# A change to a kernel

A Trainium2 kernel in raw Bass. Each change is traced through the code before it is run; then its result is given, and at the end why.

## The inputs

From the reference program:

~~~python
kernel_name = 'mk_xattn_ffn_d2_seqx_r8_f35d84'
~~~

The reference program's inputs, by name, type and shape:

~~~text
x: float32 [32, 128, 128]
ctx_1024: float32 [32, 77, 128]
L0_xattn_Wq: float32 [128, 128]
L0_xattn_bq: float32 [128]
L0_xattn_Wk: float32 [128, 128]
L0_xattn_bk: float32 [128]
L0_xattn_Wv: float32 [128, 128]
L0_xattn_bv: float32 [128]
L0_xattn_Wo: float32 [128, 128]
L0_xattn_bo: float32 [128]
L0_ffn_Wg: float32 [128, 16]
L0_ffn_w1: float32 [16, 128, 512]
L0_ffn_w2: float32 [16, 512, 128]
L1_ffn_W_up: float32 [512, 128]
L1_ffn_W_down: float32 [128, 512]
L1_ffn_W_q: float32 [512, 128]
L1_ffn_keys: float32 [4, 64, 2, 64]
L1_ffn_down_embed: float32 [512, 128]
L1_ffn_up_embed: float32 [512, 128]
~~~

## The kernel

This version passes the check below. Parts that the changes do not touch are left out, as marked.

~~~python
from contextlib import ExitStack
import numpy as np
import concourse.bass as bass
from concourse import mybir
F32 = mybir.dt.float32
BF16 = mybir.dt.bfloat16
U32 = mybir.dt.uint32
ALU = mybir.AluOpType
ACT = mybir.ActivationFunctionType
AXX = mybir.AxisListType.X
P = 128
D = 128
NT = 32
BT = 4
TT = 2 * BT
NB = NT // BT
NI = NB // 2
TK = 77
HEADS_A = 16
DH = D // HEADS_A
KJ = TK // HEADS_A
KA = KJ * HEADS_A
NE = 16
CAP = NT * P // NE
F = 512
FC = F // P
NBUF = 4
HP = 4
NK = 64
TOP = 8
PE_N = 512
XI = PE_N // NK
LATE = 4
SUMS = TOP + (TOP - 1) * LATE
DENSE = XI * NK
WIDE = DENSE + SUMS
HD = 1
EPS = 1e-5
MASKED = -1e30
DUMP = NT * P
class Steps:
    def __init__(self, eng, sem):
        self.eng, self.sem, self.n = eng, sem, 0
    def turn(self):
        self.eng.sem_clear(self.sem)
        self.n = 0
    def mark(self, ins):
        ins.then_inc(self.sem, 1)
        self.n += 1
        return self.n
    def need(self, n):
        self.eng.wait_ge(self.sem, n)
    def __call__(self, ins):
        self.need(self.mark(ins))
def program(nc, a):
    with ExitStack() as ctx:
        def sb(name, shape, dt=F32):
            return ctx.enter_context(nc.sbuf_tensor(f"{name}_sb", shape, dt))
        def sem(name):
            return ctx.enter_context(nc.semaphore(name))
        bank = [ctx.enter_context(nc.psum_tensor(f"bank{n}", [P, 512], F32)) for n in range(8)]
        two = range(2)
# ... lines 63 to 67 left out
        before = sb("before", [P, P], BF16)
# ... lines 69 to 91 left out
        wg = sb("wg", [P, NE])
        w_up_t = sb("w_up_t", [P, F])
        w_down_t = sb("w_down_t", [P, FC, D])
        down_t = sb("down_t", [P, PE_N])
        up_e = sb("up_e", [P, FC, D])
        wq1 = sb("wq1", [P, HP, D])
        keys1 = sb("keys1", [P, HP, NK])
# ... lines 99 to 131 left out
        w1 = [sb(f"w1_{b}", [P, F]) for b in range(NBUF)]
        w2 = [sb(f"w2_{b}", [P, FC, D]) for b in range(NBUF)]
        made_row = [sb(f"made_row{p}", [P, BT], U32) for p in two]
        yg = [sb(f"yg{p}", [P, BT, D]) for p in two]
# ... lines 136 to 142 left out
        picked = [sb(f"picked{p}", [P, HP, WIDE]) for p in two]
        xt = [sb(f"xt{p}", [P, P]) for p in two]
        h1 = [sb(f"h1{p}", [P, FC, P]) for p in two]
        near = [sb(f"near{p}", [P, HP, 3 * TOP]) for p in two]
        pair = [sb(f"pair{p}", [P, HP, SUMS]) for p in two]
        best = [sb(f"best{p}", [P, HP, TOP]) for p in two]
        bexp = [sb(f"bexp{p}", [P, HP, TOP]) for p in two]
        bsum = [sb(f"bsum{p}", [P, HP]) for p in two]
        w_t = [sb(f"w_t{p}", [P, FC, P]) for p in two]
        wts_kv, wts_a, wts_d, wts_z, ctx_in = map(sem, "wts_kv wts_a wts_d wts_z ctx_in".split())
        held = sem("held")
# ... lines 154 to 171 left out
        (x2_ready, cstat2_ready, crstd2_ready, cstat3_ready, crstd3_ready, cxn_ready, cxnt_mm, cxnt_ready, csc_mm, cmax_ready, cexp_ready, cpt_mm,
         cpt_ready, co_mm, x3_ready) = map(sem, (
            "x2_ready cstat2_ready crstd2_ready cstat3_ready crstd3_ready cxn_ready cxnt_mm cxnt_ready csc_mm cmax_ready cexp_ready cpt_mm "
            "cpt_ready co_mm x3_ready").split())
        (down_mm, xt3_mm, xt3_ready, cxh_ready, sim_mm, sim_ready, score_mm, up_mm, h1_ready, near_ready, vv_ready,
         best_ready, bexp_ready, norm_ready, pp_ready, picked_ready, weighed, silu_ready, tail_ready, wt_mm,
         out_mm, x4_ready) = map(sem, (
            "down_mm xt3_mm xt3_ready cxh_ready sim_mm sim_ready score_mm up_mm h1_ready near_ready vv_ready "
            "best_ready bexp_ready norm_ready pp_ready picked_ready weighed silu_ready tail_ready wt_mm "
            "out_mm x4_ready").split())
        xt_in = [sem(f"xt_in{p}") for p in two]
        wt_ready = [sem(f"wt_ready{p}") for p in two]
        def sims(p):
            return bank[4 * p + 1][:, :].rearrange("p (s h k) -> p s h k", s=2, h=HP)
        def top_y(p):
            return sims(p)[:, 0][:, :, 0:TOP]
        def most(p):
            return sims(p)[:, 0][:, :, TOP]
        stored = [sem(f"stored{p}") for p in two]
        block = ctx.enter_context(nc.Block())
        def load_expert(eng, e, b):
            eng.dma_start(w1[b][:, :], a["w1"][bass.ds(e, 1), :, :].rearrange("o m f -> m (o f)")).then_inc(w_in[b], 16)
            eng.dma_start(w2[b][:, :, :], a["w2"][bass.ds(e, 1), :, :].rearrange("o (c f) m -> f (o c) m", c=FC)
                          ).then_inc(w_in[b], 16)
        x_rows = a["x"].rearrange("b t d -> t b d")
        out_rows = a["out"].rearrange("b t d -> t b d")
        def begin(eng, sems, by=1):
            for s in sems:
                eng.sem_inc(s, by)
        def hold(eng, s, value):
            eng.wait_ge(s, value)
            eng.sem_inc(held, 1)
        @block.sync
        def _(sp):
            begin(sp, (*x_in, *xe_in, *y_out, *xt_in), 16)
            def load_blocks(i):
                for p in two:
                    sp.wait_ge(x_in[p], 16 + 32 * i)
                    sp.dma_start(x_all[:, bass.ds(i * TT + p * BT, BT), :],
                                 x_rows[:, bass.ds(i * TT + p * BT, BT), :]).then_inc(x_in[p], 16)
                    sp.dma_start(ctx_t[:, bass.ds(i * TT + p * BT, BT), :],
                                 a["ctx_t"][:, bass.ds(i * TT + p * BT, BT), :]).then_inc(x_in[p], 16)
            load_blocks(0)
            load_blocks(1)
            sp.dma_start(wq1[:, :, :], a["w_q"].rearrange("(c q) d -> q c d", q=P)).then_inc(wts_z, 16)
            sp.dma_start(keys1[:, :, :], a["keys"]).then_inc(wts_z, 16)
            for b in range(NBUF):
                load_expert(sp, b, b)
            sp.dma_start(ctx_nat[:, :, :], a["ctx"].rearrange("b k d -> k b d")).then_inc(ctx_in, 16)
            for t, src in ((w_up_t[:, :], a["w_up_t"]), (w_down_t[:, :, :], a["w_down_t"].rearrange("(c i) d -> i c d", c=FC)),
                           (down_t[:, :], a["down_t"]), (up_e[:, :, :], a["up_e"].rearrange("(c i) d -> i c d", c=FC))):
                sp.dma_start(t, src).then_inc(wts_d, 16)
            with sp.Fori(2, NI) as i:
                load_blocks(i)
            for p in two:
                sp.wait_ge(scattered[p], 16 * BT * NI)
            def load_slots(i, b):
                sp.wait_ge(xe_in[b], 16 + 16 * i)
                sp.dma_start(xe[b][:, :, :],
                             a["slots"][bass.ds(i * NBUF * CAP + b * CAP, CAP), :].rearrange("(s p) d -> p s d", p=P)
                             ).then_inc(xe_in[b], 16)
            def experts(i, more):
                for b in range(NBUF):
                    if more:
                        sp.wait_ge(xet_mm, 1 + NBUF * i + b + 1)
                        load_slots(i + 1, b)
                    sp.wait_ge(y_ready, 1 + NBUF * i + b + 1)
                    sp.dma_start(a["made"][bass.ds(i * NBUF * CAP + b * CAP, CAP), :].rearrange("(s p) d -> p s d", p=P),
                                 ye[b % 2][:, :, :]).then_inc(y_out[b % 2], 16)
                    if more:
                        load_expert(sp, i * NBUF + NBUF + b, b)
            for b in range(NBUF):
                load_slots(0, b)
            with sp.Fori(0, NE // NBUF - 1) as i:
                experts(i, True)
            experts(NE // NBUF - 1, False)
            def load_d(i):
                for p in two:
                    sp.wait_ge(up_mm, 1 + 2 * i)
                    sp.wait_ge(xt_in[p], 16 + 16 * i)
                    sp.dma_start(xt[p][:, :], x3_t[:, bass.ds(i * 2 + p, 1), :].rearrange("d o t -> d (o t)")
                                 ).then_inc(xt_in[p], 16)
            def store_d(i):
                for p in two:
                    sp.wait_ge(x4_ready, 1 + 2 * i + p + 1)
                    sp.dma_start(out_rows[:, bass.ds(i * 2 + p, 1), :],
                                 x_all[:, bass.ds(i * 2 + p, 1), :]).then_inc(stored[p], 16)
            sp.wait_ge(xt3_ready, 1 + 2)
            load_d(0)
            load_d(1)
            sp.wait_ge(xt3_ready, 1 + NB)
            with sp.Fori(2, NT // 2) as i:
                load_d(i)
                store_d(i - 2)
            store_d(NT // 2 - 2)
            store_d(NT // 2 - 1)
            for p in two:
                sp.wait_ge(stored[p], 16 * (NT // 2))
        @block.gpsimd
        def _(pool):
# ... lines 272 to 296 left out
            def root(ready, dst, src, less_mean, bias, done):
                pool.wait_ge(*ready)
                step(pool.tensor_tensor(dst, src, minus_half[:, :], ALU.pow))
                pool.tensor_tensor(bias, less_mean, dst, ALU.mult).then_inc(done, 1)
            def roots1(i):
                root((stat1_ready, i + 1), rstd[:, :], ve[:, :], nm[:, :], nb[:, :], rstd1_ready)
            def roots2(i):
                root((stat2_ready, i + 1), rstd2[:, :], ve2[:, :], nm2[:, :], nb2[:, :], rstd2_ready)
            def scatters(j):
                hold(pool, rows_ready, j + 1)
                for p in two:
                    for t in range(BT):
                        pool.indirect_dma_start(out=a["slots"], out_offset=bass.IndirectOffsetOnAxis(
                            ap=scatter_row[:, p * BT + t:p * BT + t + 1], axis=0), in_=xh[p][:, t, :], in_offset=None
                        ).then_inc(scattered[p], 16)
            def release(j):
                for p in two:
                    pool.wait_ge(scattered[p], 16 * BT * j + 16 * BT)
                pool.sem_inc(xh_free, 1)
# ... lines 316 to 333 left out
            for p in two:
                pool.wait_ge(y_out[p], 16 + 16 * (NE // 2))
            def gathers(i, p, first=False):
                if not first:
                    pool.wait_ge(x2_ready, 2 * i + p)
                pool.tensor_copy(made_row[p][:, :], gather_row[:, bass.ds(i * TT + p * BT, BT)]).then_inc(made_row_ready, 1)
# ... lines 340 to 345 left out
            def roots_c2(i):
                root((cstat2_ready, i + 1), rstd[:, :], ve[:, :], nm[:, :], nb[:, :], crstd2_ready)
            def roots_c3(i):
                root((cstat3_ready, i + 1), rstd2[:, :], ve2[:, :], nm2[:, :], nb2[:, :], crstd3_ready)
# ... lines 350 to 363 left out
            def sums(i, p):
                pool.wait_ge(near_ready, 2 * i + p + 1)
                pool.tensor_tensor(vv[p][:, :, 0:DENSE].rearrange("p h (i j) -> p h i j", i=XI),
                                   near[p][:, :, 2 * TOP:3 * TOP].unsqueeze(3).broadcast_to([P, HP, XI, NK]),
                                   sim_y[p][:, :, :].unsqueeze(2).broadcast_to([P, HP, XI, NK]),
                                   ALU.add).then_inc(vv_ready, 1)
            def weigh(i, p):
                pool.wait_ge(pp_ready, 2 * i + p + 1)
                pool.wait_ge(picked_ready, 1 + 2 * i + p + 1)
                pool.tensor_tensor(pp[p][:, :, :], pp[p][:, :, :], picked[p][:, :, :], ALU.mult).then_inc(weighed, 1)
            with pool.Fori(0, NT // 2) as i:
# ... lines 375 to 379 left out
        def _(act):
            begin(act, (*wt_ready, at_ready, xet_ready, cpt_ready, h1_ready, xt3_ready))
            for t, name in ((wk_t, "wk_t"), (wv_t, "wv_t")):
                act.dma_start(t[:, :], a[name]).then_inc(wts_kv, 16)
# ... lines 384 to 389 left out
            def copy(done, dst, src):
                act.activation(dst, src, ACT.Copy).then_inc(done, 1)
            def normalise(i, p, dst, scale, bias, done):
                for t in range(BT):
                    ins = act.activation(dst[:, t, :], x_all[:, bass.ds(i * TT + p * BT + t, 1), :].rearrange("p o d -> p (o d)"),
                                         ACT.Identity, bias=bias[:, p * BT + t:p * BT + t + 1], scale=scale[:, p * BT + t:p * BT + t + 1])
                ins.then_inc(done, 1)
            def tokens(i):
                act.wait_ge(rstd1_ready, i + 1)
                for p in two:
                    normalise(i, p, xn[p], rstd, nb, xn_ready)
            def turn(i, j, more):
                if i is not None:
                    for p in two:
                        act.wait_ge(xnt_mm, 2 * i + p + 1)
                        copy(xnt_ready, xn_t[p][:, :, :], bank[4 * p + 2][:, :].rearrange("p (b t) -> p b t", b=BT))
                    for p in two:
                        act.wait_ge(g_mm, 2 * i + p + 1)
                        act.activation(gk[p][:, :, :], bank[4 * p + 1][:, 0:BT * KA].rearrange("p (b k) -> p b k", b=BT), ACT.Copy)
                        copy(g_ready, ck[p][:, :, :], bank[4 * p + 1][0:1, BT * KA:2 * BT * KA].rearrange("p (b k) -> p b k", b=BT))
                if j is not None:
                    act.wait_ge(xh_free, 1 + j)
                    act.wait_ge(rstd2_ready, j + 1)
                    for p in two:
                        normalise(j, p, xh[p], rstd2, nb2, xh_ready)
                if i is not None:
                    for p in two:
                        act.wait_ge(shift_ready, 2 * i + p + 1)
                        act.activation(attn[p][:, :, :], attn[p][:, :, :], ACT.Exp, scale=DH ** -0.5).then_inc(exp_ready, 1)
                if j is not None:
                    for p in two:
                        act.wait_ge(xht_mm, 2 * j + p + 1)
                        copy(xht_ready, xh_t[p], bank[4 * p + 2][:, :].rearrange("p (b t) -> p b t", b=BT))
                if i is not None:
                    for p in two:
                        act.wait_ge(at_mm, 2 * i + p + 1)
                        copy(at_ready, attn_t[p][:, :, :], bank[4 * p + 3][0:KA, :].rearrange("p (b t) -> p b t", b=BT))
                if j is not None:
                    act.wait_ge(lshift_ready, j + 1)
                    act.activation(lexp[:, :, :], lexp[:, :, :], ACT.Exp).then_inc(lexp_ready, 1)
                if more:
                    tokens(i + 1)
            tokens(0)
            turn(0, None, True)
            with act.Fori(1, NI - 1) as i:
                turn(i, i - 1, True)
            turn(NI - 1, NI - 2, False)
            turn(None, NI - 1, False)
            with act.Fori(0, NE // NBUF) as i:
                def slots_out(b):
                    act.wait_ge(h_mm, 1 + NBUF * i + max(b - 1, 0))
                    act.wait_ge(xet_mm, 1 + NBUF * i + b + 1)
                    copy(xet_ready, xe_t[b % 2][:, :], bank[b % 2][:, 0:CAP])
                def relu_lo(b):
                    act.wait_ge(y_mm, 1 + NBUF * i + max(b - 1, 0))
                    act.wait_ge(h_mm, 1 + NBUF * i + b + 1)
                    act.activation(he[b % 2][:, 0:2, :], bank[2 + 2 * (b % 2)][:, :].rearrange("p (c s) -> p c s", c=2),
                                   ACT.Relu).then_inc(h_lo, 1)
# ... lines 448 to 453 left out
            def tokens(i):
                act.wait_ge(crstd2_ready, i + 1)
                for p in two:
                    normalise(i, p, xn[p], rstd, nb, cxn_ready)
            def last_tokens_out(j):
                for p in two:
                    act.wait_ge(xt3_mm, 2 * j + p + 1)
                    copy(xt3_ready, x3_t[:, bass.ds(j * TT + p * BT, BT), :],
                         bank[4 * p][:, :].rearrange("p (b t) -> p b t", b=BT))
            def turn(i, j, more):
                if i is not None:
                    for p in two:
                        act.wait_ge(cxnt_mm, 2 * i + p + 1)
                        copy(cxnt_ready, xn_t[p][:, :, :], bank[4 * p][:, :].rearrange("p (b t) -> p b t", b=BT))
                if i is not None:
                    for p in two:
                        act.wait_ge(cmax_ready, 2 * i + p + 1)
                        for t in range(BT):
                            ins = act.activation(sc[p][:, t, :], sc[p][:, t, :], ACT.Exp, bias=cmax[p][:, t:t + 1],
                                                 accum_out=csum[p][:, t:t + 1])
                        ins.then_inc(cexp_ready, 1)
                    for p in two:
                        act.wait_ge(cpt_mm, 2 * i + p + 1)
                        copy(cpt_ready, p_t[p][:, :, :], bank[4 * p + 2][0:TK, :].rearrange("p (b t) -> p b t", b=BT))
                if more:
                    tokens(i + 1)
                if j is not None:
                    last_tokens_out(j)
            tokens(0)
            turn(0, None, True)
            with act.Fori(1, NI - 1) as i:
                turn(i, i - 1, True)
            turn(NI - 1, NI - 2, False)
            def similarities(i, p):
                act.wait_ge(sim_mm, 2 * i + p + 1)
                act.activation(first[p][:, :, 2 * TOP:3 * TOP], sims(p)[:, 0, :, NK - XI:NK], ACT.Copy)
                copy(sim_ready, sim_y[p][:, :, :], sims(p)[:, 1])
            def hidden(i, p):
                act.wait_ge(up_mm, 1 + 2 * i + p + 1)
                act.activation(h1[p][:, :, :], bank[4 * p][:, :].rearrange("p (c t) -> p c t", c=FC), ACT.Silu
                               ).then_inc(h1_ready, 1)
            def exps(i, p):
                act.wait_ge(best_ready, 1 + 2 * i + p + 1)
                act.activation(bexp[p][:, :, :], best[p][:, :, :], ACT.Exp).then_inc(bexp_ready, 1)
                act.wait_ge(vv_ready, 2 * i + p + 1)
                act.activation(pp[p][:, :, :], vv[p][:, :, :], ACT.Exp).then_inc(pp_ready, 1)
            def silus(i, p):
                act.wait_ge(norm_ready, 2 * i + p + 1)
                act.wait_ge(weighed, 2 * i + p + 1)
                for h in range(HP):
                    ins = act.activation(pp[p][:, h, :], pp[p][:, h, :], ACT.Silu, scale=bsum[p][:, h:h + 1])
                ins.then_inc(silu_ready, 1)
            def weights_out(i, p):
                act.wait_ge(wt_mm, 2 * i + p + 1)
                copy(wt_ready[p], w_t[p][:, :, :], bank[4 * p][:, :].rearrange("p (c t) -> p c t", c=FC))
            def ahead(i):
                similarities(i, 0)
                similarities(i, 1)
                hidden(i, 0)
                hidden(i, 1)
            def turn(i, j, more):
                exps(i, 0)
                if j is not None:
                    weights_out(j, 1)
                exps(i, 1)
                if more:
                    ahead(i + 1)
                silus(i, 0)
                weights_out(i, 0)
                silus(i, 1)
            ahead(0)
            last_tokens_out(NI - 1)
            turn(0, None, True)
            with act.Fori(1, NT // 2 - 1) as i:
                turn(i, i - 1, True)
            turn(NT // 2 - 1, NT // 2 - 2, False)
            weights_out(NT // 2 - 1, 1)
        @block.tensor
        def _(pe):
            begin(pe, (xet_mm, h_mm, y_mm, up_mm))
            pe.wait_ge(consts, 1)
            def keys_values(i):
                for p in two:
                    pe.wait_ge(x_in[p], 16 + 32 * i + 32)
                    if i is not FIRST:
                        pe.wait_ge(shift_ready, 2 * i - 2 + p + 1)
                    kv = bank[4 * p][:, :].rearrange("p (v b k) -> p v b k", v=2, b=BT)
                    pe.matmul(kv[:, 0], wk_t[:, :], ctx_t[:, bass.ds(i * 2 * BT + p * BT, BT), 0:KA], start=True, stop=True)
                    pe.matmul(kv[:, 1], wv_t[:, :], ctx_t[:, bass.ds(i * 2 * BT + p * BT, BT), 0:KA], start=True, stop=True).then_inc(kv_mm, 1)
            def scores(i):
                for p in two:
                    pe.wait_ge(xn_ready, 2 * i + p + 1)
                    if i is not FIRST:
                        pe.wait_ge(xnt_ready, 2 * i)
                        pe.wait_ge(loc_read, i)
                    for t in range(BT):
                        ins = pe.transpose(bank[4 * p + 2][:, t * P:(t + 1) * P], xn[p][:, t, :], ident[:, :])
                    ins.then_inc(xnt_mm, 1)
                for p in two:
                    pe.wait_ge(km_ready, 2 * i + p + 1)
                    pe.wait_ge(x1_ready, 1 + 2 * i)
                    kf = km[p][:, :, :].rearrange("p b k -> p (b k)")
                    pe.matmul(bank[4 * p + 1][:, 0:BT * KA], wq[:, :], kf, start=True, stop=True)
                    pe.matmul(bank[4 * p + 1][0:1, BT * KA:2 * BT * KA], bq[:, :], kf, start=True, stop=True).then_inc(g_mm, 1)
                for p in two:
                    pe.wait_ge(xnt_ready, 2 * i + p + 1)
                    pe.wait_ge(g_ready, 2 * i + p + 1)
                    pe.wait_ge(vm_ready, 2 * i + p + 1)
                    pe.matmul(bank[4 * p][:, 0:BT * KA], ones_row[:, :], ck[p][:, :, :].rearrange("o b k -> o (b k)"),
                              start=True, stop=False)
                    for t in range(BT):
                        ins = pe.matmul(bank[4 * p][:, t * KA:(t + 1) * KA], xn_t[p][:, t, :], gk[p][:, t, :],
                                        start=False, stop=t == BT - 1)
                    ins.then_inc(sc_mm, 1)
            def values(i):
                for p in two:
                    pe.wait_ge(vm_ready, 2 * i + p + 1)
                    pe.wait_ge(at_ready, 1 + 2 * i)
                    for t in range(BT):
                        ins = pe.matmul(bank[4 * p + 3][0:KA, t * D:(t + 1) * D], vm[p][:, t, :], wo_t[:, :], start=True, stop=True)
                    ins.then_inc(u_mm, 1)
# ... lines 575 to 581 left out
            def attention(i, p):
                pe.wait_ge(at_ready, 1 + 2 * i + p + 1)
                for t in range(BT):
                    ins = pe.matmul(bank[4 * p + 1][:, t * D:(t + 1) * D], attn_t[p][:, t, :], uv[p][:, t, :], start=True, stop=True)
                ins.then_inc(o_mm, 1)
            def tokens_t(j, last=False):
                for p in two:
                    pe.wait_ge(xh_ready, 2 * j + p + 1)
                    if last:
                        pe.wait_ge(loc_read, 1 + j)
                    else:
                        pe.wait_ge(xnt_ready, 2 * j + 4)
                    for t in range(BT):
                        ins = pe.transpose(bank[4 * p + 2][:, t * P:(t + 1) * P], xh[p][:, t, :], ident[:, :])
                    ins.then_inc(xht_mm, 1)
            def logits(j):
                pe.wait_ge(xht_ready, 2 * j + 2)
                for p in two:
                    for t in range(BT):
                        ins = pe.matmul(bank[2][:, (p * BT + t) * NE:(p * BT + t + 1) * NE], xh_t[p][:, t, :], wg[:, :],
                                        start=True, stop=True)
                ins.then_inc(lg_mm, 1)
            def places(j):
                o = bank[2][:, 256:256 + TT * NE]
                pe.wait_ge(oh_ready, j + 1)
                pe.matmul(o, before[:, :], onehot[:, :, :], start=True, stop=False)
                for t in range(TT - 1):
                    left = TT - 1 - t
                    pe.matmul(o[:, (t + 1) * NE:].rearrange("p (b e) -> p b e", b=left), ones_bf[:, :],
                              onehot[:, t:t + 1, :].broadcast_to([P, left, NE]), start=False, stop=False)
                pe.wait_ge(carry_ready, 1 + j)
                pe.matmul(o.rearrange("p (b e) -> p b e", b=TT), ones_bf[:, :],
                          carry[:, :].unsqueeze(1).broadcast_to([P, TT, NE]), start=False, stop=True).then_inc(loc_mm, 1)
            FIRST = 0
            pe.wait_ge(wts_kv, 64)
            keys_values(FIRST)
            pe.wait_ge(consts, 2)
            pe.wait_ge(wts_a, 16 * 5)
            scores(FIRST)
            values(FIRST)
            probabilities_t(FIRST)
            for p in two:
                attention(FIRST, p)
            keys_values(1)
            def turn(i, more):
                scores(i)
                tokens_t(i - 1)
                values(i)
                logits(i - 1)
                probabilities_t(i)
                attention(i, 0)
                places(i - 1)
                attention(i, 1)
                if more:
                    keys_values(i + 1)
            with pe.Fori(1, NI - 1) as i:
                turn(i, True)
            turn(NI - 1, False)
            pe.wait_ge(wts_z, 32)
            pe.wait_ge(x1_ready, 1 + NB)
# ... lines 642 to 652 left out
            with pe.Fori(0, NE // NBUF) as i:
                def slots_t(b):
                    pe.wait_ge(xe_in[b], 16 + 16 * i + 16)
                    pe.wait_ge(xet_ready, 1 + NBUF * i + max(b - 1, 0))
                    for s in two:
                        ins = pe.transpose(bank[b % 2][:, s * P:(s + 1) * P], xe[b][:, s, :], ident[:, :])
                    ins.then_inc(xet_mm, 1)
                def hidden(b):
                    pe.wait_ge(w_in[b], 32 * i + 32)
                    pe.wait_ge(xet_ready, 1 + NBUF * i + b + 1)
                    for c in range(FC):
                        ins = pe.matmul(bank[2 + 2 * (b % 2) + c // 2][:, (c % 2) * CAP:(c % 2 + 1) * CAP],
                                        w1[b][:, c * P:(c + 1) * P], xe_t[b % 2][:, :], start=True, stop=True)
                    ins.then_inc(h_mm, 1)
                def make(b):
                    pe.wait_ge(h_lo, NBUF * i + b + 1)
                    pe.wait_ge(h_hi, NBUF * i + b + 1)
                    pe.wait_ge(y_ready, 1 + NBUF * i + max(b - 1, 0))
                    for s in two:
                        for c in range(FC):
                            ins = pe.matmul(bank[6 + b % 2][:, s * D:(s + 1) * D], he[b % 2][:, c, s * P:(s + 1) * P],
                                            w2[b][:, c, :], start=c == 0, stop=c == FC - 1)
                    ins.then_inc(y_mm, 1)
                slots_t(0)
                slots_t(1)
                hidden(0)
                hidden(1)
                for b in range(2, NBUF):
                    slots_t(b)
                    make(b - 2)
                    hidden(b)
                make(NBUF - 2)
                make(NBUF - 1)
            pe.wait_ge(y_ready, 1 + NE)
            pe.wait_ge(ctx_in, 16)
            def scores(i):
                for p in two:
                    pe.wait_ge(cxn_ready, 2 * i + p + 1)
                    if i is not FIRST:
                        pe.wait_ge(xt3_ready, 2 * i - 1)
                    for t in range(BT):
                        ins = pe.transpose(bank[4 * p][:, t * P:(t + 1) * P], xn[p][:, t, :], ident[:, :])
                    ins.then_inc(cxnt_mm, 1)
                for p in two:
                    pe.wait_ge(cxnt_ready, 2 * i + p + 1)
                    for t in range(BT):
                        ins = pe.matmul(bank[4 * p + 1][:, t * TK:(t + 1) * TK], xn_t[p][:, t, :],
                                        ctx_t[:, bass.ds(i * 2 * BT + p * BT + t, 1), :].rearrange("d o k -> d (o k)"),
                                        start=True, stop=True)
                    ins.then_inc(csc_mm, 1)
            def attention(i):
# ... lines 704 to 708 left out
                for p in two:
# ... lines 710 to 715 left out
                    ins.then_inc(co_mm, 1)
            def tokens_t(j, last=False):
                for p in two:
                    pe.wait_ge(cxh_ready, 2 * j + p + 1)
                    if last:
                        pe.wait_ge(h1_ready, 1 + 2)
                    else:
                        pe.wait_ge(cxnt_ready, 2 * j + 4)
                    for t in range(BT):
                        ins = pe.transpose(bank[4 * p][:, t * P:(t + 1) * P], xh[p][:, t, :], ident[:, :])
                    ins.then_inc(xt3_mm, 1)
            scores(FIRST)
            attention(FIRST)
            with pe.Fori(1, NI) as i:
                scores(i)
                attention(i)
                tokens_t(i - 1)
            pe.wait_ge(wts_d, 64)
            def keys(i):
                for p in two:
                    pe.wait_ge(xt_in[p], 32 + 16 * i)
                    pe.wait_ge(best_ready, 1 + 2 * i - 2 + p + 1 if i is not FIRST else 1)
                    pe.matmul(bank[4 * p + 1][:, :], xt[p][:, :], z1[:, :], start=True, stop=True).then_inc(sim_mm, 1)
            def scores(i):
                for p in two:
                    pe.wait_ge(picked_ready, 1 + 2 * i - 2 + p + 1 if i is not FIRST else 1)
                    pe.matmul(bank[4 * p + 2][:, :], xt[p][:, :], down_t[:, :], start=True, stop=True).then_inc(score_mm, 1)
            def up(i):
                for p in two:
                    pe.wait_ge(h1_ready, 1 + 2 * i)
                    for c in range(FC):
                        ins = pe.matmul(bank[4 * p][:, c * P:(c + 1) * P], w_up_t[:, c * P:(c + 1) * P], xt[p][:, :],
                                        start=True, stop=True)
                    ins.then_inc(up_mm, 1)
            def down(i):
                for p in two:
                    pe.wait_ge(h1_ready, 1 + 2 * i + p + 1)
                    pe.wait_ge(x4_ready, 1 + 2 * i - 2 + p + 1 if i is not FIRST else 1)
                    for c in range(FC):
                        pe.matmul(bank[4 * p + 3][:, 0:D], h1[p][:, c, :], w_down_t[:, c, :], start=c == 0, stop=False)
            def back(j, p):
                pe.wait_ge(tail_ready, 2 * j + p + 1)
                for c in range(FC):
                    for h in range(HP):
                        n = P - 1 if c == FC - 1 and h > 0 else P
                        ins = pe.matmul(bank[4 * p][0:n, c * P:(c + 1) * P], pp[p][:, h, c * P:c * P + n], ident[:, :],
                                        is_transpose=True, start=h == 0, stop=h == HP - 1)
                ins.then_inc(wt_mm, 1)
                pe.wait_ge(wt_ready[p], 1 + j + 1)
                for c in range(FC):
                    ins = pe.matmul(bank[4 * p + 3][:, 0:D], w_t[p][:, c, :], up_e[:, c, :], start=False, stop=c == FC - 1)
                ins.then_inc(out_mm, 1)
            def ahead(i):
                keys(i)
                scores(i)
                up(i)
            def turn(i, more):
                back(i - 1, 0)
                back(i - 1, 1)
                if more:
                    keys(i + 1)
                down(i)
                if more:
                    scores(i + 1)
                    up(i + 1)
            keys(FIRST)
            scores(FIRST)
            pe.wait_ge(xt3_ready, 1 + 2 * (NI - 1))
            up(FIRST)
            tokens_t(NI - 1, last=True)
            pe.wait_ge(xt3_ready, 1 + NB)
            pe.wait_ge(x3_ready, 1 + NB)
            down(FIRST)
            ahead(1)
            with pe.Fori(1, NT // 2 - 1) as i:
                turn(i, True)
            turn(NT // 2 - 1, False)
            back(NT // 2 - 1, 0)
            back(NT // 2 - 1, 1)
        @block.vector
        def _(dve):
            begin(dve, (loc_read, x1_ready, carry_ready, y_ready, x3_ready, x4_ready, x2_ready, best_ready, picked_ready))
            step = Steps(dve, dve_steps)
            def blk(i, p):
                return bass.ds(i * 2 * BT + p * BT, BT)
            def tile(i, p, t):
                return bass.ds(i * 2 * BT + p * BT + t, 1)
            def x_tile(i, p, t):
                return x_all[:, tile(i, p, t), :].rearrange("p o d -> p (o d)")
            def statistics(i, done, mv, ve, nm):
                for p in two:
                    for t in range(BT):
                        ins = dve.bn_stats(bn[:, p * BT + t, :], x_tile(i, p, t))
                step(ins)
                for t in range(TT):
                    ins = dve.bn_aggr(mv[:, t, :], bn[:, t, :])
                step(ins)
                dve.tensor_scalar(nm[:, :], mv[:, :, 0], -1.0, None, ALU.mult)
                dve.tensor_scalar(ve[:, :], mv[:, :, 1], EPS, None, ALU.add).then_inc(done, 1)
            def statistics1(i, after=None):
                if after is not None:
                    dve.wait_ge(xn_ready, 2 * after + 2)
                for p in two:
                    hold(dve, x_in[p], 16 + 32 * i + 32)
                statistics(i, stat1_ready, mv, ve, nm)
            def keys_values(i):
                for p in two:
                    dve.wait_ge(kv_mm, 2 * i + p + 1)
                    kv = bank[4 * p][:, :].rearrange("p (v b k) -> p v b k", v=2, b=BT)
                    for v, (dst, bias, done) in enumerate(((km, bk, km_ready), (vm, bv, vm_ready))):
                        dve.scalar_tensor_tensor(out=dst[p][:, :, :], in0=kv[:, v], scalar=bias[:, 0:1],
                                                 in1=head_mask[:, :].unsqueeze(1).broadcast_to([P, BT, KA]),
                                                 op0=ALU.add, op1=ALU.mult).then_inc(done, 1)
# ... lines 829 to 870 left out
            def rows(j):
# ... lines 872 to 894 left out
                step(dve.tensor_tensor(gate[:, tiles], lsum[:, :], valid[:, :], ALU.mult))
            def turn(i, j, more):
                step.turn()
                if i is not None:
                    keys_values(i)
                if more:
                    statistics1(i + 1, after=i)
                if i is not None:
                    shift(i, 0)
                    shift(i, 1)
                    divide(i, 0)
                    divide(i, 1)
                    values(i)
                if j is not None:
                    choices(j)
                    rows(j)
                if i is not None:
                    add_attention(i)
# ... lines 913 to 929 left out
                def relu_hi(b):
                    dve.wait_ge(y_mm, 1 + NBUF * i + max(b - 1, 0))
                    dve.wait_ge(h_mm, 1 + NBUF * i + b + 1)
                    dve.tensor_scalar(he[b % 2][:, 2:4, :], bank[3 + 2 * (b % 2)][:, :].rearrange("p (c s) -> p c s", c=2),
                                      0.0, None, ALU.max).then_inc(h_hi, 1)
                def rows_out(b):
                    dve.wait_ge(y_mm, 1 + NBUF * i + b + 1)
                    dve.wait_ge(y_out[b % 2], 16 + 32 * i + 16 * (b // 2))
                    dve.tensor_copy(ye[b % 2][:, :, :], bank[6 + b % 2][:, 0:CAP].rearrange("p (s d) -> p s d", s=2)
                                    ).then_inc(y_ready, 1)
# ... lines 940 to 946 left out
            def combine(i, p):
                dve.wait_ge(gathered[p], 16 * BT * i + 16 * BT)
                for t in range(BT):
                    ins = dve.scalar_tensor_tensor(out=x_tile(i, p, t), in0=yg[p][:, t, :], scalar=gate[:, tile(i, p, t)],
                                                   in1=x_tile(i, p, t), op0=ALU.mult, op1=ALU.add)
                ins.then_inc(x2_ready, 1)
            def combined_statistics(i):
                hold(dve, x2_ready, 1 + 2 * i + 2)
                statistics(i, cstat2_ready, mv, ve, nm)
            def last_tokens(j):
                dve.wait_ge(crstd3_ready, j + 1)
                for p in two:
                    for t in range(BT):
                        n = p * BT + t
                        ins = dve.tensor_scalar(xh[p][:, t, :], x_tile(j, p, t), mv2[:, n, 0:1], rstd2[:, n:n + 1],
                                                ALU.subtract, ALU.mult)
                    ins.then_inc(cxh_ready, 1)
# ... lines 964 to 970 left out
            def add_attention(i):
# ... lines 972 to 981 left out
                statistics(i, cstat3_ready, mv2, ve2, nm2)
            def turn(i, j, more):
                step.turn()
                for p in two:
                    if more:
                        combine(i + 1, p)
                    maximum(i, p)
                if more:
                    combined_statistics(i + 1)
                if j is not None:
                    last_tokens(j)
                add_attention(i)
# ... lines 994 to 997 left out
            with dve.Fori(1, NI - 1) as i:
                turn(i, i - 1, True)
            turn(NI - 1, NI - 2, False)
            def near_tops(i, p):
                hold(dve, sim_ready, 2 * i + p + 1)
                for h in range(HP):
                    ins = dve.max(first[p][:, h, TOP:2 * TOP], sims(p)[:, 0, h, 0:NK - XI])
                step(ins)
                for h in range(HP):
                    ins = dve.max(top_y(p)[:, h, :], sims(p)[:, 1, h, :])
                for h in range(HP):
                    ins = dve.max(first[p][:, h, 0:TOP], first[p][:, h, TOP:3 * TOP])
                step(ins)
                step(dve.tensor_tensor(most(p), first[p][:, :, 0], top_y(p)[:, :, 0], ALU.add))
                dve.tensor_tensor(near[p][:, :, :], first[p][:, :, :], most(p).unsqueeze(2).broadcast_to([P, HP, 3 * TOP]),
                                  ALU.subtract).then_inc(near_ready, 1)
            def best_pairs(i, p):
                dve.wait_ge(near_ready, 2 * i + p + 1)
                top = top_y(p)
                for dst, at in ((vv[p][:, :, DENSE:WIDE], TOP), (pair[p][:, :, :], 0)):
                    dve.tensor_tensor(dst[:, :, 0:TOP], near[p][:, :, at:at + 1].broadcast_to([P, HP, TOP]), top, ALU.add)
                    ins = dve.tensor_tensor(dst[:, :, TOP:SUMS].rearrange("p h (r c) -> p h r c", c=LATE),
                                            near[p][:, :, at + 1:at + TOP].unsqueeze(3).broadcast_to([P, HP, TOP - 1, LATE]),
                                            top[:, :, 0:LATE].unsqueeze(2).broadcast_to([P, HP, TOP - 1, LATE]), ALU.add)
                step(ins)
                for h in range(HP):
                    ins = dve.max(best[p][:, h, :], pair[p][:, h, :])
                ins.then_inc(best_ready, 1)
            def pick(i, p):
                got = bank[4 * p + 2]
                dve.wait_ge(best_ready, 1 + 2 * i + p + 1)
                dve.wait_ge(vv_ready, 2 * i + p + 1)
                dve.wait_ge(score_mm, 2 * i + p + 1)
                for lo, hi, scores in ((DENSE, WIDE, got[:, PE_N - 1:PE_N].broadcast_to([P, SUMS])), (0, DENSE, got[:, :])):
                    for h in range(HP):
                        ins = dve.scalar_tensor_tensor(out=picked[p][:, h, lo:hi], in0=vv[p][:, h, lo:hi],
                                                       scalar=best[p][:, h, TOP - 1:TOP], in1=scores,
                                                       op0=ALU.is_ge, op1=ALU.mult)
                ins.then_inc(picked_ready, 1)
            def norms(i, p):
                dve.wait_ge(bexp_ready, 2 * i + p + 1)
                step(dve.tensor_reduce(bsum[p][:, :], bexp[p][:, :, :], AXX, ALU.add))
                dve.reciprocal(bsum[p][:, :], bsum[p][:, :]).then_inc(norm_ready, 1)
            def tail(j, p):
                dve.wait_ge(silu_ready, 2 * j + p + 1)
                dve.tensor_reduce(pp[p][:, 0, PE_N - 1:PE_N], pp[p][:, :, PE_N - 1:WIDE], mybir.AxisListType.XY, ALU.add
                                  ).then_inc(tail_ready, 1)
            def result(j, p):
                dve.wait_ge(out_mm, 2 * j + p + 1)
                xs = x_all[:, bass.ds(2 * j + p, 1), :].rearrange("p o d -> p (o d)")
                dve.tensor_tensor(xs, xs, bank[4 * p + 3][:, 0:D], ALU.add).then_inc(x4_ready, 1)
            def stage_c_last():
                dve.wait_ge(xt3_mm, 2 * (NI - 1))
                last_tokens(NI - 1)
            def turn(i, j, more, before_picks=None):
                step.turn()
                near_tops(i, 1)
                if j is not None:
                    tail(j, 1)
                best_pairs(i, 0)
                if before_picks is not None:
                    before_picks()
                pick(i, 0)
                if j is not None:
                    result(j, 0)
                best_pairs(i, 1)
                pick(i, 1)
                norms(i, 0)
                norms(i, 1)
                if j is not None:
                    result(j, 1)
                if more:
                    near_tops(i + 1, 0)
                tail(i, 0)
            step.turn()
            near_tops(0, 0)
            turn(0, None, True, before_picks=stage_c_last)
            with dve.Fori(1, NT // 2 - 1) as i:
                turn(i, i - 1, True)
            turn(NT // 2 - 1, NT // 2 - 2, False)
            tail(NT // 2 - 1, 1)
            result(NT // 2 - 1, 0)
            result(NT // 2 - 1, 1)
def kernel(**inputs):
    from concourse import bacc
    from concourse.bass_utils import run_bass_kernel_spmd
    i = {name: np.asarray(value) for name, value in inputs.items()}
    keys = i["L1_ffn_keys"].transpose(2, 0, 3, 1)
    keys = keys.reshape(2, HP // 2, 2 * NK, NK).reshape(HP, P, NK).transpose(1, 0, 2)
    arrays = {
        "x": i["x"], "ctx": i["ctx_1024"], "ctx_t": i["ctx_1024"].transpose(2, 0, 1),
        "wq": i["L0_xattn_Wq"], "wk_t": i["L0_xattn_Wk"].T, "wv_t": i["L0_xattn_Wv"].T, "wo_t": i["L0_xattn_Wo"].T,
        "bq": i["L0_xattn_bq"], "bk": i["L0_xattn_bk"], "bv": i["L0_xattn_bv"], "bo": i["L0_xattn_bo"],
        "wg": i["L0_ffn_Wg"], "w1": i["L0_ffn_w1"], "w2": i["L0_ffn_w2"],
        "w_up_t": i["L1_ffn_W_up"].T, "w_down_t": i["L1_ffn_W_down"].T, "w_q": i["L1_ffn_W_q"], "keys": keys,
        "down_t": i["L1_ffn_down_embed"].T, "up_e": i["L1_ffn_up_embed"],
    }
    arrays = {name: np.ascontiguousarray(value) for name, value in arrays.items()}
    nc = bacc.Bacc("TRN2", target_bir_lowering=False, num_devices=1)
    args = {name: nc.dram_tensor(name, value.shape, F32, kind="ExternalInput").ap() for name, value in arrays.items()}
    args["out"] = nc.dram_tensor("out", (NT, P, D), F32, kind="ExternalOutput").ap()
    args["slots"] = nc.dram_tensor("slots", (DUMP + NT * P, D), F32, kind="Internal").ap()
    args["made"] = nc.dram_tensor("made", (NE * CAP, D), F32, kind="Internal").ap()
# ... lines 1101 to 1103 left out
~~~

## The check

Each version is built for the chip and then run in the instruction-level simulator with its race detector on. The run must end, and the outputs must be finite and agree with the reference within bounds. A version can fail by a data race, a semaphore race, a deadlock, NaN or inf, wrong values, a read of memory that it has not written, or a refusal by the build. The simulator fills memory that was never written with NaN and refuses most reads of bytes that still belong to an earlier tile.

## Change 1, to the kernel above

~~~diff
--- before.py
+++ after.py
@@ -189,6 +189,7 @@
             return sims(p)[:, 0][:, :, TOP]
         stored = [sem(f"stored{p}") for p in two]
         block = ctx.enter_context(nc.Block())
+        FIRST = 0
         def load_expert(eng, e, b):
             eng.dma_start(w1[b][:, :], a["w1"][bass.ds(e, 1), :, :].rearrange("o m f -> m (o f)")).then_inc(w_in[b], 16)
             eng.dma_start(w2[b][:, :, :], a["w2"][bass.ds(e, 1), :, :].rearrange("o (c f) m -> f (o c) m", c=FC)
@@ -486,15 +487,22 @@
             turn(NI - 1, NI - 2, False)
             def similarities(i, p):
                 act.wait_ge(sim_mm, 2 * i + p + 1)
+                if i is not FIRST:
+                    act.wait_ge(vv_ready, 2 * i - 2 + p + 1)
                 act.activation(first[p][:, :, 2 * TOP:3 * TOP], sims(p)[:, 0, :, NK - XI:NK], ACT.Copy)
                 copy(sim_ready, sim_y[p][:, :, :], sims(p)[:, 1])
             def hidden(i, p):
                 act.wait_ge(up_mm, 1 + 2 * i + p + 1)
                 act.activation(h1[p][:, :, :], bank[4 * p][:, :].rearrange("p (c t) -> p c t", c=FC), ACT.Silu
                                ).then_inc(h1_ready, 1)
+            def best_exps(i):
+                for p in two:
+                    act.wait_ge(best_ready, 1 + 2 * i + p + 1)
+                    act.activation(bexp[p][:, :, :], best[p][:, :, :], ACT.Exp).then_inc(bexp_ready, 1)
             def exps(i, p):
                 act.wait_ge(best_ready, 1 + 2 * i + p + 1)
-                act.activation(bexp[p][:, :, :], best[p][:, :, :], ACT.Exp).then_inc(bexp_ready, 1)
+                if i is not FIRST:
+                    act.wait_ge(wt_mm, 2 * i - 2 + p + 1)
                 act.wait_ge(vv_ready, 2 * i + p + 1)
                 act.activation(pp[p][:, :, :], vv[p][:, :, :], ACT.Exp).then_inc(pp_ready, 1)
             def silus(i, p):
@@ -506,27 +514,33 @@
             def weights_out(i, p):
                 act.wait_ge(wt_mm, 2 * i + p + 1)
                 copy(wt_ready[p], w_t[p][:, :, :], bank[4 * p][:, :].rearrange("p (c t) -> p c t", c=FC))
-            def ahead(i):
-                similarities(i, 0)
-                similarities(i, 1)
-                hidden(i, 0)
-                hidden(i, 1)
             def turn(i, j, more):
+                if j is not None:
+                    silus(j, 1)
                 exps(i, 0)
-                if j is not None:
+                best_exps(i)
+                if j is not None:
+                    weights_out(j, 0)
                     weights_out(j, 1)
+                if more:
+                    similarities(i + 1, 0)
+                    similarities(i + 1, 1)
                 exps(i, 1)
+                silus(i, 0)
                 if more:
-                    ahead(i + 1)
-                silus(i, 0)
-                weights_out(i, 0)
-                silus(i, 1)
-            ahead(0)
+                    hidden(i + 1, 0)
+                    hidden(i + 1, 1)
+            similarities(0, 0)
+            similarities(0, 1)
+            hidden(0, 0)
+            hidden(0, 1)
             last_tokens_out(NI - 1)
             turn(0, None, True)
             with act.Fori(1, NT // 2 - 1) as i:
                 turn(i, i - 1, True)
             turn(NT // 2 - 1, NT // 2 - 2, False)
+            silus(NT // 2 - 1, 1)
+            weights_out(NT // 2 - 1, 0)
             weights_out(NT // 2 - 1, 1)
         @block.tensor
         def _(pe):
@@ -612,7 +626,6 @@
                 pe.wait_ge(carry_ready, 1 + j)
                 pe.matmul(o.rearrange("p (b e) -> p b e", b=TT), ones_bf[:, :],
                           carry[:, :].unsqueeze(1).broadcast_to([P, TT, NE]), start=False, stop=True).then_inc(loc_mm, 1)
-            FIRST = 0
             pe.wait_ge(wts_kv, 64)
             keys_values(FIRST)
             pe.wait_ge(consts, 2)
@@ -736,62 +749,66 @@
                     pe.wait_ge(xt_in[p], 32 + 16 * i)
                     pe.wait_ge(best_ready, 1 + 2 * i - 2 + p + 1 if i is not FIRST else 1)
                     pe.matmul(bank[4 * p + 1][:, :], xt[p][:, :], z1[:, :], start=True, stop=True).then_inc(sim_mm, 1)
-            def scores(i):
-                for p in two:
-                    pe.wait_ge(picked_ready, 1 + 2 * i - 2 + p + 1 if i is not FIRST else 1)
-                    pe.matmul(bank[4 * p + 2][:, :], xt[p][:, :], down_t[:, :], start=True, stop=True).then_inc(score_mm, 1)
-            def up(i):
-                for p in two:
-                    pe.wait_ge(h1_ready, 1 + 2 * i)
-                    for c in range(FC):
-                        ins = pe.matmul(bank[4 * p][:, c * P:(c + 1) * P], w_up_t[:, c * P:(c + 1) * P], xt[p][:, :],
-                                        start=True, stop=True)
-                    ins.then_inc(up_mm, 1)
-            def down(i):
-                for p in two:
-                    pe.wait_ge(h1_ready, 1 + 2 * i + p + 1)
-                    pe.wait_ge(x4_ready, 1 + 2 * i - 2 + p + 1 if i is not FIRST else 1)
-                    for c in range(FC):
-                        pe.matmul(bank[4 * p + 3][:, 0:D], h1[p][:, c, :], w_down_t[:, c, :], start=c == 0, stop=False)
-            def back(j, p):
+            def up(i, p):
+                pe.wait_ge(h1_ready, 1 + 2 * i - 2 + p + 1 if i is not FIRST else 1)
+                for c in range(FC):
+                    ins = pe.matmul(bank[4 * p][:, c * P:(c + 1) * P], w_up_t[:, c * P:(c + 1) * P], xt[p][:, :],
+                                    start=True, stop=True)
+                ins.then_inc(up_mm, 1)
+            def scores(i, p):
+                pe.wait_ge(picked_ready, 1 + 2 * i - 2 + p + 1 if i is not FIRST else 1)
+                pe.matmul(bank[4 * p + 2][:, :], xt[p][:, :], down_t[:, :], start=True, stop=True).then_inc(score_mm, 1)
+            def down(i, p):
+                pe.wait_ge(h1_ready, 1 + 2 * i + p + 1)
+                pe.wait_ge(x4_ready, 1 + 2 * i - 2 + p + 1 if i is not FIRST else 1)
+                for c in range(FC):
+                    pe.matmul(bank[4 * p + 3][:, 0:D], h1[p][:, c, :], w_down_t[:, c, :], start=c == 0, stop=False)
+            def back(j, p, more=True):
                 pe.wait_ge(tail_ready, 2 * j + p + 1)
+                if more:
+                    pe.wait_ge(h1_ready, 1 + 2 * j + 2 + p + 1)
                 for c in range(FC):
                     for h in range(HP):
                         n = P - 1 if c == FC - 1 and h > 0 else P
                         ins = pe.matmul(bank[4 * p][0:n, c * P:(c + 1) * P], pp[p][:, h, c * P:c * P + n], ident[:, :],
                                         is_transpose=True, start=h == 0, stop=h == HP - 1)
                 ins.then_inc(wt_mm, 1)
+            def add_experts(j, p):
                 pe.wait_ge(wt_ready[p], 1 + j + 1)
                 for c in range(FC):
                     ins = pe.matmul(bank[4 * p + 3][:, 0:D], w_t[p][:, c, :], up_e[:, c, :], start=False, stop=c == FC - 1)
                 ins.then_inc(out_mm, 1)
-            def ahead(i):
-                keys(i)
-                scores(i)
-                up(i)
-            def turn(i, more):
-                back(i - 1, 0)
-                back(i - 1, 1)
+            def turn(i, j, more):
+                if j is not None:
+                    back(j, 0)
+                    back(j, 1)
                 if more:
                     keys(i + 1)
-                down(i)
-                if more:
-                    scores(i + 1)
-                    up(i + 1)
+                if j is not None:
+                    add_experts(j, 0)
+                    add_experts(j, 1)
+                for p in two:
+                    down(i, p)
+                    if more:
+                        scores(i + 1, p)
+                        up(i + 1, p)
             keys(FIRST)
-            scores(FIRST)
+            for p in two:
+                scores(FIRST, p)
             pe.wait_ge(xt3_ready, 1 + 2 * (NI - 1))
-            up(FIRST)
+            for p in two:
+                up(FIRST, p)
             tokens_t(NI - 1, last=True)
             pe.wait_ge(xt3_ready, 1 + NB)
             pe.wait_ge(x3_ready, 1 + NB)
-            down(FIRST)
-            ahead(1)
+            turn(FIRST, None, True)
             with pe.Fori(1, NT // 2 - 1) as i:
-                turn(i, True)
-            turn(NT // 2 - 1, False)
-            back(NT // 2 - 1, 0)
-            back(NT // 2 - 1, 1)
+                turn(i, i - 1, True)
+            turn(NT // 2 - 1, NT // 2 - 2, False)
+            for p in two:
+                back(NT // 2 - 1, p, more=False)
+            for p in two:
+                add_experts(NT // 2 - 1, p)
         @block.vector
         def _(dve):
             begin(dve, (loc_read, x1_ready, carry_ready, y_ready, x3_ready, x4_ready, x2_ready, best_ready, picked_ready))
@@ -1051,26 +1068,29 @@
                 last_tokens(NI - 1)
             def turn(i, j, more, before_picks=None):
                 step.turn()
-                near_tops(i, 1)
+                best_pairs(i, 1)
                 if j is not None:
                     tail(j, 1)
-                best_pairs(i, 0)
                 if before_picks is not None:
                     before_picks()
                 pick(i, 0)
+                norms(i, 0)
+                pick(i, 1)
                 if j is not None:
                     result(j, 0)
-                best_pairs(i, 1)
-                pick(i, 1)
-                norms(i, 0)
                 norms(i, 1)
                 if j is not None:
                     result(j, 1)
                 if more:
                     near_tops(i + 1, 0)
+                    best_pairs(i + 1, 0)
                 tail(i, 0)
+                if more:
+                    near_tops(i + 1, 1)
             step.turn()
             near_tops(0, 0)
+            best_pairs(0, 0)
+            near_tops(0, 1)
             turn(0, None, True, before_picks=stage_c_last)
             with dve.Fori(1, NT // 2 - 1) as i:
                 turn(i, i - 1, True)
~~~

### Trace

1. Hunks in order.
- `FIRST = 0` moves from the tensor block to `program`.
- ScalarE `similarities`: new wait on `vv_ready`. It touches `first`, `sim_y` and bank 4p+1.
- `best_exps` is split off (`best` to `bexp`), and `exps` gains a wait on `wt_mm`.
- ScalarE `turn`: `silus(j,1)` and both `weights_out` move to the next turn; `hidden(i+1)` comes last.
- TensorE: `up`, `scores` and `down` become per p. `back` gains a wait on `h1_ready` and loses its accumulation, now `add_experts`. Banks 4p, 4p+2 and 4p+3.
- VectorE: `best_pairs(i+1,0)` and `near_tops(i+1,1)` move into turn i, `best_pairs(i,1)` opens the turn, and `norms(i,0)` goes between the picks.

2. `FIRST`: the blocks are nested in `program`, so the name resolves. `i` is literal 0 only in the first calls. `similarities(i + 1, 0)` from turn 0 passes 1, and loop values are not the object 0. `exps(0,p)` skips `wt_mm`, correctly, since no `back` precedes it.

3. Does the start run? Seeds of 1: `best_ready`, `picked_ready`, `h1_ready`, `up_mm`, `x4_ready`, `wt_ready[p]`, `xt3_ready`.
- TensorE: `keys(0)` sets `sim_mm` 2; `scores(0)`; `up(0)` sets `up_mm` 3.
- ScalarE: `similarities(0,*)` sets `sim_ready` 2; `hidden(0,*)` sets `h1_ready` 3; then `last_tokens_out`.
- VectorE: `near_tops(0,0)`, `best_pairs(0,0)` (best 2), `near_tops(0,1)`, `best_pairs(0,1)` (best 3), then `stage_c_last`, which waits for `xt3_mm` 6. That gives `cxh_ready`; `tokens_t(NI - 1, last=True)` needs `h1_ready` 3, already there. `xt3_ready` reaches 9 and the prologue is free.

4. Turn 0.
- ScalarE `exps(0,0)` needs best 2 and vv 1; `best_exps(0)` needs best 3; both are met.
- VectorE `pick(0,0)`, then `norms(0,0)` with `bexp_ready` 1, then `pick(0,1)` with vv 2.
- TensorE `keys(1)` needs best 2 and 3; `down(0,0)` h1 2; `scores(1,0)` picked 2; `up(1,0)` h1 2.
- ScalarE `similarities(1,*)` needs `sim_mm` 3, 4 and vv 1, 2; then `exps(0,1)`, `silus(0,0)` and `hidden(1,*)` with `up_mm` 4, 5.
- VectorE `near_tops(1,0)` needs sim 3, `tail(0,0)` silu 1, `near_tops(1,1)` sim 4. Nothing circular.

5. Turn 1.
- ScalarE `silus(0,1)` needs norm 2 and weighed 2. TensorE `back(0,0)` needs tail 1 and h1 4; `back(0,1)` needs tail 2 and h1 5. VectorE reaches `tail(0,1)` after `best_pairs(1,1)`, on silu 2.
- `exps(1,0)` needs `wt_mm` 1, best 4, vv 3; `best_exps(1)` best 5; `weights_out(0,*)` `wt_mm` 1, 2. `add_experts(0,p)` needs `wt_ready[p]` 2.
- `down(1,0)` needs x4 2 from `result(0,0)`, which sits behind `pick(1,1)`; that needs `score_mm` 4, issued in TensorE's turn 0. No cycle.
- SyncE: `load_d(2)` needs `up_mm` 5, met by turn 0; `store_d(0)` needs x4 3, given in turn 1, before `load_d(3)` feeds `keys(3)`.
- The body of the Pool loop is left out. The printed `sums` and `weigh` need near, pp and picked counts that are all supplied without waiting on later Pool work.

6. Last trip, i=15: `back(14,0)` waits for h1 32, which `hidden(15,0)` gives. The tail uses `more=False`, so no h1 34 is asked for. `silus(15,1)` gives silu 32, `tail(15,1)` tail 32, `back(15,1)` `wt_mm` 32, and `wt_ready` reaches 17 as `add_experts(15,p)` asks. Counts end level.

7. Bank 4p holds `up`, then transposes. Can `back(0,0)` overwrite what `hidden(1,0)` reads? `pe.wait_ge(h1_ready, 1 + 2 * j + 2 + p + 1)` is 4 and closes it. Can `up(2,0)` overwrite what `weights_out(0,0)` reads? `add_experts(0,0)` waited for `wt_ready[0]` 2 first. `up(1,p)` against `last_tokens_out`: `xt3_ready` 9.

8. Bank 4p+3: `down(i,p)` opens the group with `start=c == 0`, and `add_experts(i,p)` closes it a turn later. The next start there, `down(i+1,p)`, follows it and waits on x4 for `result(i,p)`. Intervening matmuls go to other banks, so no written-bits are cleared in between; the Trainium skill's PSUM page limits such a clear to the bank written.

9. `h1[p]`: `hidden(i+1,p)` waits for `up(i+1,p)`, issued after `down(i,p)`. The Trainium skill's TensorE page says MATMULs complete in program order. `w_t[p]` is closed alike: `back(i,p)` follows `add_experts(i-1,p)`. `xt[p]`: `up` is still the last reader for each p, and `load_d` waits for both.

10. `sim_y` and `first`: `similarities(i+1,p)` now runs earlier, but `vv_ready, 2 * i - 2 + p + 1` proves that the former `sums` has read `sim_y`, and it follows `near_ready`. Bank 4p+1: `keys(i+1)` waits for `best_ready`, raised after the last read of `top_y`.

11. `vv[1]`: ScalarE reads it in `exps(i,1)`, now after `similarities(i+1,1)`. So `sim_ready` does not protect it from `best_pairs(i+1,1)`. Is there another edge? VectorE's `tail(i,0)` comes before `near_tops(i+1,1)` and waits for `silus(i,0)`, which ScalarE issues after `exps(i,1)`; the Trainium skill's PSUM page calls that queue strict FIFO. Pool's `sums(i+1,1)` waits for the same later `near_ready`. Closed. For `vv[0]`, `similarities(i+1,0)` follows `exps(i,0)`, and `near_tops(i+1,0)` waits for it.

12. Others.
- `best`: `norms(i,1)` waits for `bexp_ready` 2i+2 before `best_pairs(i+1,0)`.
- `bexp`: `best_exps(i+1)` waits for best counts raised after the stepped reduce.
- `bsum[1]` and `picked[1]`: `tail(i-1,1)` waits for silu 2i before `pick(i,1)` and `norms(i,1)`. `bsum[0]` and `picked[0]`: `tail(i-1,0)` waits for silu 2i-1 in the previous turn.
- `pp`: `exps` waits for `wt_mm` of the former `back(·,p)`.
- `near`: both picks waited for `vv_ready` first.
- Same-engine reads on VectorE are kept behind `near_ready`, `best_ready` and `step`. `step.turn()` clears a semaphore with every increment already waited for.

13. No operand changes form and no allocation is added. Nothing found stays open. The riskiest access is `best_pairs(i+1,1)` writing `vv[1]` against `exps(i,1)`; `dve.wait_ge(silu_ready, 2 * j + p + 1)` in `tail(i,0)` closes it. A pass is the forecast, with the unseen Pool order as the residue.

Verdict before the run: it passes the check (chance of passing: 91 in 100).

### Result

The version passed the check. It also gave the right result on a Trainium2 chip.

## Why change 1 passed

A near version failed with a data race:

~~~text
RaceCondition: Single-core race (core 0)
WRITE(sim_y1_sb) without proper synchronization with prior op READ(sim_y1_sb) which is Pool instruction #131, but this WRITE is only synchronized with Pool instructions through #130.
Prior Instruction I-714 :  PL TensorTensor wait:S[near_ready]>=R[Pool_tmp_711] out=[dt.float32@arena_sb_set+2192:[[8768, 128], [548, 4], [1, 512]]] in=[dt.float32@near1_sb_set+16:[[96, 128], [24, 4], [1, 8], [0, 64]], dt.float32@sim_y1_sb_set:[[256, 128], [64, 4], [0, 8], [1, 64]]] op=AluOpType.add  update:S[vv_ready]++1
[cut]
~~~

From that version to this one:

~~~diff
--- before.py
+++ after.py
@@ -190,4 +190,5 @@
         stored = [sem(f"stored{p}") for p in two]
         block = ctx.enter_context(nc.Block())
+        FIRST = 0
         def load_expert(eng, e, b):
             eng.dma_start(w1[b][:, :], a["w1"][bass.ds(e, 1), :, :].rearrange("o m f -> m (o f)")).then_inc(w_in[b], 16)
@@ -248,5 +249,4 @@
             def load_d(i):
                 for p in two:
-                    sp.wait_ge(score_mm, 2 * i)
                     sp.wait_ge(up_mm, 1 + 2 * i)
                     sp.wait_ge(xt_in[p], 16 + 16 * i)
@@ -488,4 +488,6 @@
             def similarities(i, p):
                 act.wait_ge(sim_mm, 2 * i + p + 1)
+                if i is not FIRST:
+                    act.wait_ge(vv_ready, 2 * i - 2 + p + 1)
                 act.activation(first[p][:, :, 2 * TOP:3 * TOP], sims(p)[:, 0, :, NK - XI:NK], ACT.Copy)
                 copy(sim_ready, sim_y[p][:, :, :], sims(p)[:, 1])
@@ -500,4 +502,6 @@
             def exps(i, p):
                 act.wait_ge(best_ready, 1 + 2 * i + p + 1)
+                if i is not FIRST:
+                    act.wait_ge(wt_mm, 2 * i - 2 + p + 1)
                 act.wait_ge(vv_ready, 2 * i + p + 1)
                 act.activation(pp[p][:, :, :], vv[p][:, :, :], ACT.Exp).then_inc(pp_ready, 1)
@@ -623,5 +627,4 @@
                 pe.matmul(o.rearrange("p (b e) -> p b e", b=TT), ones_bf[:, :],
                           carry[:, :].unsqueeze(1).broadcast_to([P, TT, NE]), start=False, stop=True).then_inc(loc_mm, 1)
-            FIRST = 0
             pe.wait_ge(wts_kv, 64)
             keys_values(FIRST)
@@ -788,6 +791,6 @@
                     down(i, p)
                     if more:
+                        scores(i + 1, p)
                         up(i + 1, p)
-                        scores(i + 1, p)
             keys(FIRST)
             for p in two:
~~~

The easiest place to break is `sim_y[1]`. Pool's `sums(i,1)` reads it, and ScalarE's `similarities(i+1,1)` overwrites it.

Before the change, ScalarE reached that overwrite through `ahead(i + 1)`, after `exps(i, 1)`. The `act.wait_ge(vv_ready, 2 * i + p + 1)` there asks for 2i+2 and so proved the read finished. Now both `similarities` calls precede `exps(i, 1)`. Of the turn's `vv_ready` waits only the one in `exps(i, 0)` stands before them, and it proves no more than 2i+1, the read of `sim_y[0]`. `sim_mm` does not prove that Pool's `sums(i,1)` finished.

The added `act.wait_ge(vv_ready, 2 * i - 2 + p + 1)`, called with i+1 and p=1, asks for 2i+2 again. `FIRST = 0` in `program` lets ScalarE skip it on the first trip.

The near version lacks this wait. Its message names the pair: the write of `sim_y1_sb` against Pool instruction #131, I-714, whose update is `S[vv_ready]++1`, with synchronization only through #130. The deciding rule comes from the message and the code: a rewrite needs a wait that covers the other engine's last read. The Trainium skill's overview also states that engines synchronize only through semaphores. This version passed the simulator and was right on a chip; the near version on a chip: not run.

The trace in hindsight. The forecast was right. Step 10 decided it: it names the earlier `similarities(i+1,p)` and closes `sim_y` with the `vv_ready` wait. Step 13 ranked `vv[1]` as riskiest instead; the near version's run shows a race on `sim_y[1]`, which the trace had also closed.

Step 1 is false in "both `weights_out` move to the next turn": `weights_out(j, 1)` already stood in the next turn, and only the call for p=0 moved.

Step 5 left the Pool loop's order open because its body is not printed; the pass settles that doubt for the simulator, and the chip run gave a right result. Step 2's "loop values are not the object 0" rested on builder behaviour that is not printed.

To carry over. When a producer's rewrite of a buffer is moved ahead of another instruction on its queue, check whether that instruction's wait was the only proof that a third engine had finished reading, for each buffer index separately.
